# A change to a kernel

A Trainium2 kernel in raw Bass. Each change is traced through the code before it is run; then its result is given, and at the end why.

## The reference

~~~python
import numpy as np
import jax
import jax.numpy as jnp
def _softmax(x, axis=-1):
    return jax.nn.softmax(x, axis=axis)
def _gelu(x):
    return jax.nn.gelu(x, approximate=True)
def _silu(x):
    return jax.nn.silu(x)
def _sigmoid(x):
    return jax.nn.sigmoid(x)
def _layernorm(x, axis=-1, eps=1e-05):
    m = jnp.mean(x, axis=axis, keepdims=True)
    v = jnp.var(x, axis=axis, keepdims=True)
    return (x - m) / jnp.sqrt(v + eps)
def _scatter_add(tgt, idx, src, axis=0):
    return tgt.at[idx].add(src)
def _segment_sum(src, seg, n):
    return jax.ops.segment_sum(src, seg, n)
kernel_name = 'mk_adaln_d1_jaxref_r8_7c9596'
def setup_inputs(seed: int=0):
    np.random.seed(seed)
    _w = jnp.asarray
    def _L0_attn_setup():
        import jax, jax.numpy as jnp
        import numpy as np
        D_MODEL = 128
        N_HEADS = 16
        D_HEAD = D_MODEL // N_HEADS
        B, T = (2, 256)
        EPS = 1e-05
        key = jax.random.key(seed)
        ks = jax.random.split(key, 5)
        s = 1.0 / np.sqrt(D_MODEL)
        return {'x': jax.random.normal(ks[0], (B, T, D_MODEL), dtype=jnp.float32), 'W_q': jax.random.normal(ks[1], (D_MODEL, D_MODEL), dtype=jnp.float32) * s, 'W_k': jax.random.normal(ks[2], (D_MODEL, D_MODEL), dtype=jnp.float32) * s, 'W_v': jax.random.normal(ks[3], (D_MODEL, D_MODEL), dtype=jnp.float32) * s, 'W_o': jax.random.normal(ks[4], (D_MODEL, D_MODEL), dtype=jnp.float32) * s, 'gn_weight': jnp.ones((D_MODEL,), dtype=jnp.float32), 'gn_bias': jnp.zeros((D_MODEL,), dtype=jnp.float32)}
    _L0_attn_in = _L0_attn_setup()
    def _L0_ffn_setup():
        import jax, jax.numpy as jnp
        import numpy as np
        B, S, H = (8, 128, 128)
        FF = 512
        E = 8
        TOP_K = 2
        LN_EPS = 1e-12
        def _layernorm(x, w, b):
            mu = jnp.mean(x, axis=-1, keepdims=True)
            var = jnp.mean(jnp.square(x - mu), axis=-1, keepdims=True)
            return (x - mu) * jax.lax.rsqrt(var + LN_EPS) * w + b
        key = jax.random.key(seed)
        ks = jax.random.split(key, 8)
        sc_h = 1.0 / np.sqrt(H)
        sc_ff = 1.0 / np.sqrt(FF)
        return {'hidden_states': jax.random.normal(ks[0], (B, S, H), jnp.float32), 'router_w': jax.random.normal(ks[1], (E, H), jnp.float32) * sc_h, 'router_b': jnp.zeros((E,), jnp.float32), 'w1': jax.random.normal(ks[2], (E, FF, H), jnp.float32) * sc_h, 'b1': jax.random.normal(ks[3], (E, FF), jnp.float32) * 0.01, 'w2': jax.random.normal(ks[4], (E, H, FF), jnp.float32) * sc_ff, 'b2': jax.random.normal(ks[5], (E, H), jnp.float32) * 0.01, 'ln_w': jnp.ones((H,), jnp.float32), 'ln_b': jnp.zeros((H,), jnp.float32)}
    _L0_ffn_in = _L0_ffn_setup()
    _L0_c = _w((lambda *s: np.random.randn(*s).astype(np.float32) * 0.05)(4, 128))
    _L0_wmod = _w((lambda *s: np.random.randn(*s).astype(np.float32) * 0.05)(128, 6 * 128) * 128 ** (-0.5))
    _d = {'L0_attn_x': _L0_attn_in['x'], 'L0_attn_W_q': _L0_attn_in['W_q'], 'L0_attn_W_k': _L0_attn_in['W_k'], 'L0_attn_W_v': _L0_attn_in['W_v'], 'L0_attn_W_o': _L0_attn_in['W_o'], 'L0_attn_gn_weight': _L0_attn_in['gn_weight'], 'L0_attn_gn_bias': _L0_attn_in['gn_bias'], 'L0_ffn_router_w': _L0_ffn_in['router_w'], 'L0_ffn_router_b': _L0_ffn_in['router_b'], 'L0_ffn_w1': _L0_ffn_in['w1'], 'L0_ffn_b1': _L0_ffn_in['b1'], 'L0_ffn_w2': _L0_ffn_in['w2'], 'L0_ffn_b2': _L0_ffn_in['b2'], 'L0_ffn_ln_w': _L0_ffn_in['ln_w'], 'L0_ffn_ln_b': _L0_ffn_in['ln_b'], 'L0_c': _L0_c, 'L0_wmod': _L0_wmod}
    _x0 = _d['L0_attn_x']
    _d['L0_attn_x'] = jax.random.normal(jax.random.fold_in(jax.random.key(seed), 1), (4, 1024, 128), dtype=_x0.dtype)
    del _x0
    return _d
def reference(L0_attn_x, L0_attn_W_q, L0_attn_W_k, L0_attn_W_v, L0_attn_W_o, L0_attn_gn_weight, L0_attn_gn_bias, L0_ffn_router_w, L0_ffn_router_b, L0_ffn_w1, L0_ffn_b1, L0_ffn_w2, L0_ffn_b2, L0_ffn_ln_w, L0_ffn_ln_b, L0_c, L0_wmod):
    def _L0_attn_ref(x, W_q, W_k, W_v, W_o, gn_weight, gn_bias):
        import jax, jax.numpy as jnp
        import numpy as np
        D_MODEL = 128
        N_HEADS = 16
        D_HEAD = D_MODEL // N_HEADS
        B, T = (2, 256)
        EPS = 1e-05
        b, t, dm = x.shape
        h, dh = (N_HEADS, D_HEAD)
        gammas = 1.0 - 2.0 ** (-5.0 - jnp.arange(h, dtype=jnp.float32))
        q = (x @ W_q.T).reshape(b, t, h, dh)
        k = (x @ W_k.T).reshape(b, t, h, dh)
        v = (x @ W_v.T).reshape(b, t, h, dh)
        idx = jnp.arange(t)
        diff = idx[:, None] - idx[None, :]
        pow_ = jnp.maximum(diff, 0).astype(jnp.float32)
        decay = jnp.where(diff >= 0, gammas[:, None, None] ** pow_, 0.0)
        scale = jnp.sqrt(jnp.float32(dh))
        attn = jnp.einsum('bihd,bjhd->bhij', q, k) * decay[None] / scale
        y = jnp.einsum('bhij,bjhd->bihd', attn, v)
        mean = y.mean(axis=(1, 3), keepdims=True)
        var = y.var(axis=(1, 3), keepdims=True)
        yn = (y - mean) / jnp.sqrt(var + EPS)
        yn = yn.reshape(b, t, dm) * gn_weight + gn_bias
        return yn @ W_o.T
    def _L0_ffn_ref(hidden_states, router_w, router_b, w1, b1, w2, b2, ln_w, ln_b):
        import jax, jax.numpy as jnp
        import numpy as np
        B, S, H = (8, 128, 128)
        FF = 512
        E = 8
        TOP_K = 2
        LN_EPS = 1e-12
        def _layernorm(x, w, b):
            mu = jnp.mean(x, axis=-1, keepdims=True)
            var = jnp.mean(jnp.square(x - mu), axis=-1, keepdims=True)
            return (x - mu) * jax.lax.rsqrt(var + LN_EPS) * w + b
        b, s, h = hidden_states.shape
        flat = hidden_states.reshape(-1, h)
        logits = flat @ router_w.T + router_b
        topk_vals, topk_idx = jax.lax.top_k(logits, TOP_K)
        topk_w = jax.nn.softmax(topk_vals, axis=-1)
        out = jnp.zeros_like(flat)
        n_exp = w1.shape[0]
        for e in range(n_exp):
            cw = jnp.sum(jnp.where(topk_idx == e, topk_w, 0.0), axis=-1)
            y = jax.nn.gelu(flat @ w1[e].T + b1[e], approximate=False)
            y = y @ w2[e].T + b2[e]
            out = out + y * cw[:, None]
        out = out.reshape(b, s, h) + hidden_states
        return _layernorm(out, ln_w, ln_b)
    x = L0_attn_x
    mod = (_silu(L0_c) @ L0_wmod).reshape(L0_c.shape[0], 6, 1, -1)
    sa, ca, ga, sb, cb, gb = (mod[:, 0], mod[:, 1], mod[:, 2], mod[:, 3], mod[:, 4], mod[:, 5])
    ga = (2 * (ga >= 0) - 1) * jnp.maximum(jnp.abs(ga), 0.25)
    gb = (2 * (gb >= 0) - 1) * jnp.maximum(jnp.abs(gb), 0.25)
    h = _layernorm(x, axis=-1) * (1 + ca) + sa
    x = x + ga * _L0_attn_ref(h, L0_attn_W_q, L0_attn_W_k, L0_attn_W_v, L0_attn_W_o, L0_attn_gn_weight, L0_attn_gn_bias)
    h = _layernorm(x, axis=-1) * (1 + cb) + sb
    x = x + gb * _L0_ffn_ref(h, L0_ffn_router_w, L0_ffn_router_b, L0_ffn_w1, L0_ffn_b1, L0_ffn_w2, L0_ffn_b2, L0_ffn_ln_w, L0_ffn_ln_b)
    return x
_drawn_inputs = setup_inputs
def setup_inputs(seed=0):
    import zlib
    import numpy as np
    out = dict(_drawn_inputs(seed))
    spreads = {'L0_attn_gn_weight': (1.0, 0.2),
     'L0_attn_gn_bias': (0.0, 0.312),
     'L0_ffn_router_b': (0.0, 0.371),
     'L0_ffn_ln_w': (1.0, 0.2),
     'L0_ffn_ln_b': (0.0, 0.359)}
    factors = {'L0_ffn_b1': 49.789, 'L0_ffn_b2': 34.184}
    for name, (base, spread) in spreads.items():
        noise = np.random.default_rng([zlib.crc32(name.encode()), seed]).standard_normal(out[name].shape)
        drawn = base * np.exp(spread * noise) if base else spread * noise
        out[name] = jnp.asarray(drawn.astype(out[name].dtype))
    for name, factor in factors.items():
        out[name] = (out[name] * factor).astype(out[name].dtype)
    return out
~~~

## The kernel

This version passes the check below. Parts that the changes do not touch are left out, as marked.

~~~python
from contextlib import ExitStack
import numpy as np
import concourse.bass as bass
from concourse import mybir
F32 = mybir.dt.float32
I32 = mybir.dt.int32
ACT = mybir.ActivationFunctionType
ALU = mybir.AluOpType
AX = mybir.AxisListType
P = 128
HEADS = 16
DH = P // HEADS
BATCHES = 4
# ... lines 14 to 22 stand in the diff
TOKENS = TILES * P
TOP_K = 2
SLOTS = 256
# ... lines 26 to 28 left out
ROW = P + 2
WIDE = 4
RING = 4
STEPS = TOP_K * TOKENS // SLOTS + EXPERTS - 1
ROUNDS = -(-STEPS // RING)
LAST_ROUND = STEPS - RING * (ROUNDS - 1)
EPS = 1e-5
EPS_FFN = 1e-12
STAGES = 15
AB_STEPS = TILES + STAGES
EARLY = 4
# ... lines 40 to 58 stand in the diff
        "token": np.arange(P)[:, None] + P * np.arange(TILES)[None, :],
        "rank": np.tile(np.arange(EXPERTS, 0, -1.0)[None, :], (P, 1)),
        "decay": decay,
    }
    return {k: np.ascontiguousarray(v, np.float32) for k, v in tables.items()}
def plan_tables():
    e = np.arange(EXPERTS)
    tables = {
        "fill": np.tile(SLOTS * np.arange(TOKENS // SLOTS), EXPERTS),
        "upto": (e[None, :] <= e[:, None]).ravel(),
        "step": np.repeat(np.arange(STEPS), EXPERTS),
        "index": np.arange(STEPS),
# ... lines 71 to 76 left out
def offsets(widths):
    at, out = 0, {}
# ... lines 79 to 82 left out
def build(nc, x, weights, consts, experts, plan, out):
# ... lines 84 to 88 left out
    with ExitStack() as ctx:
        def sb(name, cols, parts=P, dtype=F32):
            return ctx.enter_context(nc.sbuf_tensor(name, [parts, cols], dtype))
# ... lines 92 to 95 left out
        def const(name):
            return CONST[:, const_at[name][0]:const_at[name][1]]
        def wgt(name):
            return WGT[:, weight_at[name][0]:weight_at[name][1]]
        X = sb("X", TILES * P)
        YT = sb("YT", TILES * P)
        ROWS = [sb(f"ROWS_{k}", TILES * ROW) for k in range(TOP_K)]
# ... lines 103 to 105 left out
        mean1, rstd1 = sb("mean1", TILES), sb("rstd1", TILES)
# ... lines 107 to 112 left out
        shiftT, scaleT = sb("shiftT", TILES), sb("scaleT", TILES)
        MOD = sb("MOD", BATCHES * 4 * P)
        gate = sb("gate", 2 * BATCHES * P)
        WOG = sb("WOG", BATCHES * P)
# ... lines 117 to 120 left out
        hT = [sb(f"hT_{p}", P) for p in range(2)]
        QK = [sb(f"QK_{p}", 2 * P) for p in range(2)]
        Qm = [sb(f"Qm_{p}", HEADS * P) for p in range(2)]
# ... lines 124 to 132 stand in the diff
        h2t = [sb(f"h2t_{g}", WIDE * P) for g in range(2)]
        BE = TPB * EXPERTS
        route = sb("route", 4 * BE)
        CHOSEN = sb("CHOSEN", BE)
        CHOSEN_BEFORE = sb("CHOSEN_BEFORE", EXPERTS)
        chosen_sum = sb("chosen_sum", EXPERTS)
        topv = sb("topv", 4 * TPB)
        slotf = sb("slotf", TOP_K * TPB)
        SLOT = sb("SLOT", TOP_K * TILES, dtype=I32)
# ... lines 142 to 147 left out
        IN = [sb(f"IN_{r}", NS * ROW) for r in range(RING)]
        EW = [sb(f"EW_{r}", EXPERT_COLS) for r in range(RING)]
        DEST = [sb(f"DEST_{p}", NS, dtype=I32) for p in range(2)]
        INT = [sb(f"INT_{p}", SLOTS) for p in range(2)]
# ... lines 152 to 158 stand in the diff
        BB, QB, KB, YB = bank[0], bank[1], bank[2], bank[3]
        TB = QB[:, 2 * P:3 * P]
        SC = bank[4:8]
# ... lines 162 to 164 left out
        dve_chain, act_step, pool_step, silu_ready = sem("dve_chain"), sem("act_step"), sem("pool_step"), sem("silu_ready")
        tick_done = sem("tick_done")
        var_ready, rstd_ready = sem("var_ready"), sem("rstd_ready")
        mod_ready, mod_read = sem("mod_ready"), sem("mod_read")
        h0_ready, h0T_ready, hT_ready = sem("h0_ready"), sem("h0T_ready"), sem("hT_ready")
        qk_ps, qk_ready, kv_ready, qm_ready = sem("qk_ps"), sem("qk_ready"), sem("kv_ready"), sem("qm_ready")
        qm2_ready = sem("qm2_ready")
        kvs_ready, qd_ready = sem("kvs_ready"), sem("qd_ready")
        sc_ready, p_ready = sem("sc_ready"), sem("p_ready")
        u_ready, um_ready, s_ready = sem("u_ready"), sem("um_ready"), sem("s_ready")
        y_ready, YT_ready = sem("y_ready"), sem("YT_ready")
# ... lines 176 to 196 left out
        def need(eng, s, value):
            if isinstance(value, int) and value <= 0:
                return
            eng.wait_ge(s, value)
        def phases_a_b(eng, step, stage, early=None):
            for t in range(EARLY):
                step(t, t % 2)
                if early:
                    early(t)
            with eng.Fori(EARLY // 2, TPB // 2) as pair:
                step(2 * pair, 0)
                step(2 * pair + 1, 1)
            for t in range(TPB, AB_STEPS):
                if t < TILES:
                    step(t, t % 2)
                if stage:
                    stages(stage, t)
        def stages(stage, t):
            if isinstance(t, int):
# ... lines 216 to 218 left out
        def expert_loop(eng, step):
            for r in range(RING):
                step(r, r)
            with eng.Fori(1, ROUNDS - 1) as turn:
# ... lines 223 to 226 left out
        def cols(tensor, t, n=P):
            return tensor[:, t * n:(t + 1) * n] if isinstance(t, int) else tensor[:, bass.ds(t * n, n)]
        def last_tile(t):
            return isinstance(t, int) and t == TILES - 1
        def near_end(t):
            return isinstance(t, int) and t >= TILES - 2
        @block.sync
        def _(sp):
# ... lines 235 to 261 left out
            sp.wait_ge(scattered, 16 * TOP_K * TILES)
# ... lines 263 to 267 left out
            def load_back(g):
                need(sp, sum_a, g - 3)
                dst = BACK[g % 4].rearrange("p (k n d) -> p k n d", k=TOP_K, d=P)
                for k in range(TOP_K):
                    sp.dma_start(dst[:, k], back_v[g][:, k]).then_inc(back_loaded[g % 4], 16)
# ... lines 273 to 275 left out
            for g in range(TILES // WIDE):
                load_back(g)
            for g in range(TILES // WIDE):
                store(g)
            sp.wait_ge(stored, 16 * TILES // WIDE)
# ... lines 281 to 291 stand in the diff
            nc.gpsimd.memset(pad[:, :, P:ROW], float(NOWHERE)).then_inc(pool_step, 1)
            step = [0]
            def rsqrt(dst, src):
                step[0] += 1
                pool.wait_ge(var_ready, step[0])
                n = dst.shape[1]
                nc.gpsimd.tensor_tensor(dst, src, minus_half[:, 0:n], ALU.pow).then_inc(rstd_ready, 1)
            def rsqrt_tiles(dst, b):
                at = slice(b * TPB, (b + 1) * TPB)
                rsqrt(dst[:, at], var[:, at])
# ... lines 302 to 314 stand in the diff
            def early(t):
                if t + 1 < BATCHES:
                    rsqrt_tiles(rstd1, t + 1)
            def b_stage(b, s):
                if s == 1:
                    rsqrt(gsc[:, 4 * b + 3:4 * b + 4], gsc[:, 4 * b + 2:4 * b + 3])
                if s == 4:
                    rsqrt_tiles(rstd2, b)
                    pool.wait_ge(rstd_ready, BATCHES + 2 * b + 2)
                    at = slice(b * TPB, (b + 1) * TPB)
                    nc.gpsimd.tensor_tensor(mean2[:, at], mean2[:, at], rstd2[:, at], ALU.mult).then_inc(shift2_ready, 1)
                if s >= 11:
                    if s == 11:
                        pool.wait_ge(slot_ready, b + 1)
                        pool.wait_ge(row_ready, 2 * TOP_K * (b + 1))
                    for n in range((s - 11) * TPB // 4, (s - 10) * TPB // 4):
                        t = b * TPB + n
                        for k in range(TOP_K):
                            at = (b * TOP_K + k) * TPB + n
# ... lines 334 to 339 left out
            def send_back(i, r):
# ... lines 341 to 343 left out
                nc.gpsimd.tensor_tensor(tick[:, 0:1], tick[:, 1:2], tick[:, 1:2], ALU.add).then_inc(tick_done, 1)
                for n in range(NS):
                    nc.gpsimd.indirect_dma_start(
                        returned, bass.IndirectOffsetOnAxis(DEST[p][:, n:n + 1], 0),
                        RES[p][:, n * P:(n + 1) * P], None,
                        bounds_check=TOP_K * TOKENS - 1, oob_is_err=False).then_inc(sent_back[p], 16)
# ... lines 350 to 362 left out
        def _(act):
            act.wait_ge(wgt_loaded, 16)
            nc.scalar.activation(silu[:, 0:BATCHES], wgt("cT"), ACT.Exp, scale=-1.0).then_inc(act_step, 1)
            def front(u, p):
                need(act, h0T_ready, u + 1)
                need(act, kv_ready, u - 1)
                nc.scalar.activation(hT[p][:, :], TB[:, 0:P], ACT.Identity, bias=cols(shiftT, u, 1),
# ... lines 370 to 386 stand in the diff
                if isinstance(t, int):
                    stages(b_stage, t)
                if not near_end(t):
                    front(t + 2, p)
                y_back(t)
            def norm_y(g, b):
                act.wait_ge(gn_ready, b + 1)
                need(act, att_ready, g - 1)
                for n in range(WIDE):
                    last = nc.scalar.activation(yn[g % 2][:, n * P:(n + 1) * P], cols(YT, g * WIDE + n), ACT.Identity,
                                                bias=gsc[:, 4 * b:4 * b + 1], scale=gsc[:, 4 * b + 3:4 * b + 4])
                last.then_inc(yn_ready, 1)
            def normalise_x2(b, p):
                act.wait_ge(shift2_ready, b + 1)
                need(act, h2_ready, 2 * (b - 1) + p + 1)
                for n in range(WIDE):
                    t = b * TPB + p * WIDE + n
                    last = nc.scalar.activation(hn[p][:, n * P:(n + 1) * P], cols(X, t), ACT.Identity,
                                                bias=cols(mean2, t, 1), scale=cols(rstd2, t, 1))
                last.then_inc(n2_ready, 1)
            def h2_back(g, p):
                act.wait_ge(h2T_ready, g + 1)
                need(act, lg_ready, g // 2)
                nc.scalar.activation(h2t[p][:, :], BB[:, :], ACT.Copy).then_inc(h2t_ready, 1)
                for k in range(TOP_K):
                    dst = ROWS[k][:, g * WIDE * ROW:(g + 1) * WIDE * ROW].rearrange("p (n d) -> p n d", d=ROW)
# ... lines 413 to 449 left out
            for b in range(BATCHES):
                act.wait_ge(shift_ready, b + 1)
                for g in (2 * b, 2 * b + 1):
                    for n in range(WIDE):
                        t = g * WIDE + n
                        last = nc.scalar.activation(fin[g][:, n * P:(n + 1) * P], ROWS[0][:, t * ROW:t * ROW + P],
                                                    ACT.Identity, bias=cols(mean1, t, 1), scale=cols(rstd1, t, 1))
                    last.then_inc(fin_a, 1)
        @block.tensor
        def _(pe):
            mm = nc.tensor.matmul
            pe.wait_ge(wgt_loaded, 16)
            pe.wait_ge(silu_ready, 1)
            for n in range(2):
                mm(BB[:, n * BATCHES:(n + 1) * BATCHES], wgt("wmod")[:, n * P:(n + 1) * P],
                   silu[:, 2 * BATCHES:3 * BATCHES], start=True, stop=True, skip_group_check=True)\
                    .then_inc(mod_ready, 1)
            for b in range(BATCHES):
                mm(SC[b][:, :], cols(silu_bc, b), wgt("wmod")[:, 2 * P:6 * P],
                   start=True, stop=True).then_inc(mod_ready, 1)
            def transpose_in(u, p):
                need(pe, h0_ready, u + 1)
# ... lines 472 to 522 stand in the diff
                pe.wait_ge(yn_ready, g + 1)
                if p == 0:
                    need(pe, rank_read, b)
                else:
                    pe.wait_ge(x2_ready, g)
                for n in range(WIDE):
                    last = mm(BB[:, n * P:(n + 1) * P], yn[p][:, n * P:(n + 1) * P], cols(WOG, b), start=True,
                              stop=True, skip_group_check=True)
                last.then_inc(att_ready, 1)
            def h2_transpose(b, p):
# ... lines 533 to 538 left out
                for n in range(WIDE):
                    at = slice(n * P, (n + 1) * P)
                    last = nc.tensor.transpose(BB[:, at], h2[p][:, at], const("ident"))
                last.then_inc(h2T_ready, 1)
            def b_stage(b, s):
# ... lines 544 to 552 left out
                if s == 8:
                    pe.wait_ge(h2t_ready, 2 * b + 2)
                    for t in range(TPB):
                        at = t % WIDE * P
                        last = mm(BB[:, t * EXPERTS:(t + 1) * EXPERTS], h2t[t // WIDE][:, at:at + P], wgt("rwT"),
                                  start=True, stop=True, skip_group_check=True)
                    last.then_inc(lg_ready, 1)
                if s == 10:
# ... lines 561 to 563 left out
                    mm(BB[:, 0:BE], const("before"), CHOSEN[:, :], start=True, stop=False, skip_group_check=True)
                    tiles = lambda ap, n: ap.unsqueeze(1).broadcast_to((P, n, EXPERTS))
                    for n in range(TPB - 1):
                        mm(BB[:, (n + 1) * EXPERTS:BE], const("ones"),
                           tiles(CHOSEN[:, n * EXPERTS:(n + 1) * EXPERTS], TPB - 1 - n), start=False, stop=False,
                           skip_group_check=True)
                    last = mm(BB[:, 0:BE], const("ones"), tiles(CHOSEN_BEFORE[:, :], TPB), start=False, stop=True,
                              skip_group_check=True)
                    last.then_inc(rank_ready, 1)
# ... lines 573 to 582 stand in the diff
            pe.wait_ge(total_ready, BATCHES)
            mm(bank[6][:, 0:EXPERTS], const("ones"), CHOSEN_BEFORE[:, :], start=True, stop=True)\
                .then_inc(count_ready, 1)
            pe.wait_ge(plan_ready, 3)
            def transpose_rows(r):
                for n in range(NS):
                    last = nc.tensor.transpose(bank[4 + r % 2][:, n * P:(n + 1) * P], IN[r][:, n * ROW:n * ROW + P],
                                               const("ident"))
                last.then_inc(inT_ps, 1)
# ... lines 592 to 599 left out
            def second_layer(i, r):
                p = r % 2
                need(pe, res_ready, i - 1)
                for n in range(NS):
                    for f in range(FC):
                        if n == 0:
                            need(pe, hid_ready, i * FC + f + 1)
                        last = mm(bank[6 + p][:, n * P:(n + 1) * P], HID[f][:, n * P:(n + 1) * P],
                                  EW[r][:, FF + f * P:FF + (f + 1) * P], start=(f == 0), stop=(f == FC - 1),
                                  skip_group_check=True)
                last.then_inc(moe_ready, 1)
# ... lines 611 to 630 left out
        def _(dve):
# ... lines 632 to 637 left out
            def moments(stats, mean, variance, tmp, eps, sign=1.0):
# ... lines 639 to 645 left out
                v.scalar_tensor_tensor(out=variance, in0=tmp, scalar=0.25, in1=variance, op0=ALU.mult,
                                       op1=ALU.add).then_inc(var_ready, 1)
# ... lines 648 to 656 left out
            def first_stats(b):
                dve.wait_ge(x_loaded[b], 16)
                for t in range(b * TPB, (b + 1) * TPB):
                    last = v.bn_stats(cols(stat, t, 6), cols(X, t))
                link(last)
                at = slice(b * TPB, (b + 1) * TPB)
                moments(stat[:, b * TPB * 6:(b + 1) * TPB * 6], mean1[:, at], var[:, at], half[:, at], EPS)
# ... lines 664 to 667 left out
            v.tensor_scalar(scaleT[:, :].rearrange("p (b t) -> p b t", b=BATCHES), per_batch(ca), 1.0, None,
                            ALU.add).then_inc(mod_read, 1)
            mod = MOD[:, :].rearrange("p (b k d) -> p b k d", b=BATCHES, k=4)
            three = lambda tensor: tensor[:, 0:BATCHES * P].rearrange("p (b d) -> p b d", b=BATCHES)
            spread = lambda ap: ap.unsqueeze(1).broadcast_to((P, BATCHES, P))
            def clamp_gate(k):
                g = mod[:, :, k, :]
                hi = gate[:, BATCHES * P:].rearrange("p (b d) -> p b d", b=BATCHES)
                link(v.scalar_tensor_tensor(out=hi, in0=g, scalar=-1.0, in1=g, op0=ALU.mult, op1=ALU.max))
                link(v.tensor_scalar(hi, hi, 0.25, None, ALU.max))
                link(v.tensor_scalar(three(gate), g, 0.0, 2.0, ALU.is_ge, ALU.mult))
                link(v.scalar_tensor_tensor(out=gate[:, 0:BATCHES * P], in0=gate[:, 0:BATCHES * P], scalar=-1.0,
                                            in1=gate[:, BATCHES * P:], op0=ALU.add, op1=ALU.mult))
            def early(t):
                if t + 1 < BATCHES:
                    first_stats(t + 1)
                else:
                    dve.wait_ge(mod_read, 2 + BATCHES)
                    clamp_gate(0)
                    link(v.tensor_tensor(three(WOG), three(gate), spread(wgt("woT")), ALU.mult))
                    link(v.tensor_scalar(mod[:, :, 2, :], mod[:, :, 2, :], 1.0, None, ALU.add))
                    for k in range(TOP_K):
                        dst = ROWS[k][:, :].rearrange("p (t d) -> p t d", d=ROW)[:, :, P]
                        link(v.tensor_scalar(dst, const("token"), float(k * TOKENS), None, ALU.add))
                    dve.wait_ge(rstd_ready, BATCHES)
            def normalise(u, p):
                need(dve, h0T_ready, u - 1)
                v.tensor_scalar(h0[p][:, :], cols(X, u), cols(mean1, u, 1), cols(rstd1, u, 1), ALU.subtract,
                                ALU.mult).then_inc(h0_ready, 1)
# ... lines 697 to 733 stand in the diff
                    y_stats(TILES - 1)
                dve.wait_ge(ystat_ready, (b + 1) * TPB)
                ys = ystat[:, b * TPB * 6:(b + 1) * TPB * 6].rearrange("p (n s) -> p n s", s=3)
# ... lines 737 to 739 left out
                v.tensor_reduce(mean_c, mu, AX.X, ALU.add)
                link(v.tensor_tensor(sq, mu, mu, ALU.mult))
                v.tensor_scalar(mean_c, mean_c, 1.0 / (2 * TPB), None, ALU.mult)
                link(v.scalar_tensor_tensor(out=sq, in0=sq, scalar=P / 2.0, in1=m2, op0=ALU.mult, op1=ALU.add))
                link(v.tensor_reduce(square_c, sq, AX.X, ALU.add))
                v.tensor_scalar(square_c, square_c, 1.0 / SEQ, None, ALU.mult).then_inc(gmean_ready, 1)
            mean_h, square_h, var_h, rstd_h = [lambda b, n=n: gsc[:, 4 * b + n:4 * b + n + 1] for n in range(4)]
            def head_variance(b):
# ... lines 748 to 752 left out
                v.tensor_scalar(var_h(b), var_h(b), EPS, None, ALU.add).then_inc(var_ready, 1)
            def norm_affine(b):
                dve.wait_ge(rstd_ready, BATCHES + 2 * b + 1)
                link(v.tensor_scalar(rstd_h(b), rstd_h(b), wgt("gn_w"), None, ALU.mult))
                link(v.tensor_tensor(mean_h(b), mean_h(b), rstd_h(b), ALU.mult))
                v.tensor_scalar(mean_h(b), mean_h(b), -1.0, wgt("gn_b"), ALU.mult, ALU.add).then_inc(gn_ready, 1)
            def residual(b, p):
# ... lines 760 to 762 left out
                v.tensor_tensor(x4, BB[:, :], x4, ALU.add).then_inc(x2_ready, 1)
# ... lines 764 to 794 left out
            def first_choice(b):
                dve.wait_ge(lg_ready, b + 1)
                v.tensor_tensor(te(0), BB[:, 0:BE].rearrange("p (t e) -> p t e", e=EXPERTS), over(wgt("r_b")),
                                ALU.add).then_inc(lg_read, 1)
# ... lines 799 to 808 left out
            def weights_and_slots(b):
# ... lines 810 to 812 left out
                v.tensor_tensor(te(0), BB[:, 0:BE].rearrange("p (t e) -> p t e", e=EXPERTS),
                                over(const("region")), ALU.add).then_inc(rank_read, 1)
# ... lines 815 to 823 left out
                v.tensor_copy(SLOT[:, b * TOP_K * TPB:(b + 1) * TOP_K * TPB], slotf[:, :]).then_inc(slot_ready, 1)
                link(v.tensor_reduce(chosen_sum[:, :], CHOSEN[:, :].rearrange("p (t e) -> p e t", e=EXPERTS), AX.X,
                                     ALU.add))
                v.tensor_tensor(CHOSEN_BEFORE[:, :], CHOSEN_BEFORE[:, :], chosen_sum[:, :], ALU.add)\
                 .then_inc(total_ready, 1)
            def b_stage(b, s):
# ... lines 830 to 833 left out
                if s in (3, 4):
                    residual(b, s - 3)
# ... lines 836 to 842 stand in the diff
                dve.wait_ge(mod_ready, 3 + b)
                v.tensor_copy(MOD[:, b * 4 * P:(b + 1) * 4 * P], SC[b][:, :]).then_inc(mod_read, 1)
            keys_values(0, 0)
            dve.wait_ge(decay_loaded, 16)
            phases_a_b(dve, step, b_stage, early)
            dve.wait_ge(count_ready, 1)
            dve.wait_ge(plan_loaded, 16)
            at, work = 0, {}
            for name, n in [("count", EXPERTS), ("steps", EXPERTS), ("upto", EXPERTS), ("end", EXPERTS),
                            ("past", STEPS * EXPERTS), ("spent", STEPS * EXPERTS), ("expert", STEPS),
                            ("start", STEPS), ("used", STEPS), ("skip", STEPS), ("begun", EXPERTS * (TOKENS // SLOTS))]:
                work[name] = plan_w[:, at:at + n]
# ... lines 855 to 894 left out
            def take_dest(i, r):
# ... lines 896 to 909 left out
                last.then_inc(res_ready, 1)
# ... lines 911 to 919 left out
            def add_results(g):
                dve.wait_ge(back_loaded[g % 4], 16 * TOP_K * (g // 4 + 1))
# ... lines 922 to 925 left out
                v.tensor_tensor(h, four(back[:, 0:half_of]), four(back[:, half_of:]), ALU.add).then_inc(sum_a, 1)
                dve.wait_ge(sum_a, g + 1)
                v.tensor_tensor(rows, h, rows, ALU.add).then_inc(sum_b, 1)
# ... lines 929 to 936 left out
            def shift(b):
                at = slice(b * TPB, (b + 1) * TPB)
                dve.wait_ge(rstd_ready, 3 * BATCHES + b + 1)
                v.scalar_tensor_tensor(out=mean1[:, at], in0=mean1[:, at], scalar=-1.0, in1=rstd1[:, at],
                                       op0=ALU.mult, op1=ALU.mult).then_inc(shift_ready, 1)
            def scale(b):
                for g in (2 * b, 2 * b + 1):
                    dve.wait_ge(fin_a, g + 1)
                    v.tensor_tensor(four(fin[g]), four(fin[g]), all4(cols(LNW, b)), ALU.mult).then_inc(fin_b, 1)
# ... lines 946 to 988 left out
~~~

## The check

Each version is built for the chip and then run in the instruction-level simulator with its race detector on. The run must end, and the outputs must be finite and agree with the reference within bounds. A version can fail by a data race, a semaphore race, a deadlock, NaN or inf, wrong values, a read of memory that it has not written, or a refusal by the build. The simulator fills memory that was never written with NaN and refuses most reads of bytes that still belong to an earlier tile.

## Change 1, to the kernel above

~~~diff
--- before.py
+++ after.py
@@ -14,9 +14,13 @@
 SEQ = 1024
 TILES = BATCHES * SEQ // P
 TPB = SEQ // P
+C = 64
+CPT = P // C
 GROUPS = 4
 HPG = HEADS // GROUPS
-LANE = 32 + DH
+HALF = HEADS // 2
+POOL_HEADS = 10
+LANE = 64 + DH
 EXPERTS = 8
 FF = 512
 FC = FF // P
@@ -40,19 +44,20 @@
 def shape_constants():
     gamma = 1.0 - 2.0 ** (-5.0 - np.arange(HEADS, dtype=np.float64))
     head = np.arange(P) // DH
-    j, i = np.arange(P)[:, None], np.arange(P)[None, :]
+    j, i = np.arange(C)[:, None], np.arange(C)[None, :]
     decay = np.where(i >= j, gamma[:, None, None] ** np.maximum(i - j, 0), 0.0) / np.sqrt(DH)
-    decay = decay.transpose(1, 0, 2).reshape(P, HEADS * P)
-    last = np.arange(TILES) % TPB == TPB - 1
+    decay = np.tile(decay.transpose(1, 0, 2).reshape(C, HEADS * C), (CPT, 1))
+    qdec = np.tile(gamma[head][:, None] ** (i + 1) / np.sqrt(DH), (1, CPT))
+    chunk = np.arange(TILES * CPT)
     tables = {
         "ident": np.eye(P),
         "same_head": (head[:, None] == head[None, :]),
         "head_mean": (head[:, None] == head[None, :]) / DH,
-        "qdec": gamma[head][:, None] ** (i + 1) / np.sqrt(DH),
-        "kdec": gamma[head][None, :] ** (P - 1 - j),
+        "qdec": qdec,
+        "qdec_first": np.where(np.arange(P)[None, :] < C, 0.0, qdec),
+        "kdec": np.tile(gamma[head][None, :] ** (C - 1 - j), (CPT, 1)),
         "of_head": (head[:, None] == np.arange(HEADS)[None, :]),
-        "carry": np.where(last[None, :], 0.0, gamma[head][:, None] ** P),
-        "keep": np.tile(1.0 - last[None, :], (P, 1)),
+        "carry": np.where(chunk[None, :] % (TPB * CPT) == 0, 0.0, gamma[head][:, None] ** C),
         "before": (np.arange(P)[:, None] < np.arange(P)[None, :]),
         "ones": np.ones((P, P)),
         "region": np.tile(REGION * np.arange(EXPERTS)[None, :], (P, 1)),
@@ -124,9 +129,9 @@
         Qd = [sb(f"Qd_{p}", P) for p in range(2)]
         V = [sb(f"V_{p}", GROUPS * HPG * LANE) for p in range(2)]
         Kd = [sb(f"Kd_{p}", P) for p in range(2)]
-        PR = [sb(f"PR_{p}", HEADS * P) for p in range(2)]
-        UM = sb("UM", P)
-        STATE = [sb(f"STATE_{p}", P) for p in range(2)]
+        PR = [sb(f"PR_{p}", HEADS * C) for p in range(2)]
+        UM = sb("UM", CPT * P)
+        STATE = [sb(f"STATE_{n}", GROUPS * 64) for n in range(2 * CPT)]
         yn = [sb(f"yn_{g}", WIDE * P) for g in range(2)]
         hn = [sb(f"hn_{g}", WIDE * P) for g in range(2)]
         h2 = [sb(f"h2_{g}", WIDE * P) for g in range(2)]
@@ -152,7 +157,7 @@
         HID = [sb(f"HID_{f}", SLOTS) for f in range(FC)]
         RES = [sb(f"RES_{p}", SLOTS) for p in range(2)]
         tick = sb("tick", 2)
-        BACK = [PR[r // 2][:, r % 2 * TOP_K * WIDE * P:(r % 2 + 1) * TOP_K * WIDE * P] for r in range(4)]
+        BACK = [buffer[:, 0:TOP_K * WIDE * P] for buffer in PR + V]
         fin = [Qm[g // 4][:, g % 4 * WIDE * P:(g % 4 + 1) * WIDE * P] for g in range(TILES // WIDE)]
         fstat = sb("fstat", TILES * 6)
         bank = [ctx.enter_context(nc.psum_tensor(f"bank{n}", [P, 512], F32)) for n in range(8)]
@@ -281,11 +286,12 @@
         @block.gpsimd
         def _(pool):
             nc.gpsimd.memset(minus_half[:, :], -0.5).then_inc(pool_step, 1)
-            nc.gpsimd.memset(STATE[0][:, :], 0.0).then_inc(pool_step, 1)
+            for n in range(2 * CPT):
+                nc.gpsimd.memset(STATE[n][:, :], 0.0).then_inc(pool_step, 1)
             nc.gpsimd.memset(CHOSEN_BEFORE[:, :], 0.0).then_inc(pool_step, 1)
             nc.gpsimd.memset(tick[:, :], 0.0).then_inc(pool_step, 1)
             nc.gpsimd.memset(PADDING[:, :], 0.0).then_inc(pool_step, 1)
-            pool.wait_ge(pool_step, 5)
+            pool.wait_ge(pool_step, 8)
             for p in range(2):
                 nc.gpsimd.memset(V[p][:, :], 0.0).then_inc(pool_step, 1)
             pad = PADDING[:, :].rearrange("p (n d) -> p n d", d=ROW)
@@ -302,13 +308,15 @@
             rsqrt_tiles(rstd1, 0)
             def queries(u, p):
                 need(pool, qk_ready, u + 1)
-                need(pool, sc_ready, GROUPS * (u - 1))
-                nc.gpsimd.tensor_tensor(Qm[p][:, 0:HEADS // 2 * P].rearrange("p (h i) -> p h i", i=P),
-                                        QK[p][:, 0:P].unsqueeze(1).broadcast_to((P, HEADS // 2, P)),
-                                        const("of_head")[:, 0:HEADS // 2].unsqueeze(2)
-                                        .broadcast_to((P, HEADS // 2, P)), ALU.mult).then_inc(qm_ready, 1)
+                need(pool, sc_ready, 2 * (u - 1))
+                nc.gpsimd.tensor_tensor(Qm[p][:, 0:POOL_HEADS * P].rearrange("p (h i) -> p h i", i=P),
+                                        QK[p][:, 0:P].unsqueeze(1).broadcast_to((P, POOL_HEADS, P)),
+                                        const("of_head")[:, 0:POOL_HEADS].unsqueeze(2)
+                                        .broadcast_to((P, POOL_HEADS, P)), ALU.mult).then_inc(qm_ready, 1)
                 need(pool, y_ready, u - 1)
-                nc.gpsimd.tensor_tensor(Qd[p][:, :], QK[p][:, 0:P], const("qdec"), ALU.mult).then_inc(qd_ready, 1)
+                first = isinstance(u, int) and u % TPB == 0
+                nc.gpsimd.tensor_tensor(Qd[p][:, :], QK[p][:, 0:P], const("qdec_first" if first else "qdec"),
+                                        ALU.mult).then_inc(qd_ready, 1)
             def a_step(t, p):
                 if not last_tile(t):
                     queries(t + 1, 1 - p)
@@ -370,17 +378,22 @@
                                      scale=cols(scaleT, u, 1)).then_inc(hT_ready, 1)
             def queries_keys(u, p):
                 need(act, qk_ps, u + 1)
-                need(act, sc_ready, GROUPS * (u - 1))
+                need(act, sc_ready, 2 * (u - 1))
                 need(act, qd_ready, u - 1)
                 nc.scalar.activation(QK[p][:, :], QB[:, 0:2 * P], ACT.Copy).then_inc(qk_ready, 1)
                 need(act, qk_ready, u + 1)
-                for h in range(HEADS // 2, HEADS):
+                for h in range(POOL_HEADS, HEADS):
                     last = nc.scalar.activation(Qm[p][:, h * P:(h + 1) * P], QK[p][:, 0:P], ACT.Copy,
                                                 scale=const("of_head")[:, h:h + 1])
                 last.then_inc(qm2_ready, 1)
             def y_back(t):
                 need(act, y_ready, t + 1)
-                nc.scalar.activation(cols(YT, t), YB[:, 0:P], ACT.Copy).then_inc(YT_ready, 1)
+                for g in range(GROUPS):
+                    for c in range(CPT):
+                        src = YB[64 * (g % 2) + 32 * c:64 * (g % 2) + 32 * (c + 1), g // 2 * C:(g // 2 + 1) * C]
+                        dst = cols(YT[32 * g:32 * (g + 1), :], 2 * t + c, C)
+                        last = nc.scalar.activation(dst, src, ACT.Copy)
+                last.then_inc(YT_ready, 1)
             def step(t, p):
                 if not last_tile(t):
                     queries_keys(t + 1, 1 - p)
@@ -472,51 +485,67 @@
                 need(pe, hT_ready, u)
                 need(pe, qk_ready, u)
                 nc.tensor.transpose(TB, h0[p][:, :], const("ident")).then_inc(h0T_ready, 1)
-            def project(u, p):
+            def project_qk(u, p):
                 need(pe, hT_ready, u + 1)
                 need(pe, qk_ready, u)
                 mm(QB[:, 0:P], wgt("wqT"), hT[p][:, :], start=True, stop=True)
                 mm(QB[:, P:2 * P], wgt("wkT"), hT[p][:, :], start=True, stop=True, skip_group_check=True)\
                     .then_inc(qk_ps, 1)
+            def project_kv(u, p):
                 need(pe, kvs_ready, u)
-                need(pe, um_ready, u - 1)
+                need(pe, um_ready, u)
                 mm(KB[:, 0:2 * P], hT[p][:, :], WGT[:, weight_at["wvT"][0]:weight_at["wkT2"][1]],
                    start=True, stop=True, skip_group_check=True).then_inc(kv_ready, 1)
             def scores(t, p):
                 need(pe, qm_ready, t + 1)
-                for g in range(GROUPS):
-                    if g == GROUPS // 2:
+                q = Qm[p][:, :].rearrange("p (h i) -> p h i", i=P)
+                for s in range(2):
+                    if s == 1:
                         need(pe, qm2_ready, t + 1)
-                    need(pe, p_ready, GROUPS * (t - 1) + g + 1)
-                    mm(SC[g][:, :], QK[p][:, P:2 * P], Qm[p][:, g * HPG * P:(g + 1) * HPG * P], start=True,
-                       stop=True).then_inc(sc_ready, 1)
+                    need(pe, p_ready, 2 * (t - 2) + s + 1)
+                    for c in range(CPT):
+                        at = slice(c * C, (c + 1) * C)
+                        last = mm(SC[2 * p + s][at, :], QK[p][:, P + c * C:P + (c + 1) * C],
+                                  q[:, s * HALF:(s + 1) * HALF, at], start=True, stop=True)
+                    last.then_inc(sc_ready, 1)
             def state_update(t, p):
-                need(pe, kvs_ready, min(t + 2, TILES) if isinstance(t, int) else t + 2)
+                need(pe, kvs_ready, t + 1)
                 need(pe, um_ready, t)
-                values = V[p][:, :].rearrange("p (h c) -> p h c", c=LANE)[:, :, 0:DH]
-                mm(KB[:, 2 * P:3 * P], Kd[p][:, :], values, start=True, stop=True, skip_group_check=True)\
-                    .then_inc(u_ready, 1)
+                values = V[p][:, :].rearrange("p (h c) -> p h c", c=LANE)
+                for c in range(CPT):
+                    last = mm(KB[:, (2 + c) * P:(3 + c) * P], Kd[p][:, :], values[:, :, 32 * c:32 * c + DH],
+                              start=True, stop=True, skip_group_check=True)
+                last.then_inc(u_ready, 1)
             def outputs(t, p):
                 need(pe, YT_ready, t)
                 need(pe, qd_ready, t + 1)
-                need(pe, s_ready, t)
-                mm(YB[:, 0:P], STATE[p][:, :], Qd[p][:, :], start=True, stop=False, skip_group_check=True)
-                need(pe, p_ready, GROUPS * (t + 1))
+                need(pe, s_ready, 2 * t + 1)
+                out_at = lambda g: (slice(64 * (g % 2), 64 * (g % 2 + 1)), slice(g // 2 * C, (g // 2 + 1) * C))
+                for c in range(CPT):
+                    for g in range(GROUPS):
+                        rows, at = out_at(g)
+                        mm(YB[rows, at], STATE[2 * p + c][:, 64 * g:64 * (g + 1)], Qd[p][:, c * C:(c + 1) * C],
+                           start=(c == 0), stop=False, skip_group_check=True)
                 for a in range(HPG):
                     for g in range(GROUPS):
-                        at, h = g * HPG * LANE + 32 * a, g * HPG + a
-                        last = mm(YB[32 * g:32 * (g + 1), 0:P], V[p][:, at:at + 32], PR[p][:, h * P:(h + 1) * P],
+                        if a == 0 and g % 2 == 0:
+                            need(pe, p_ready, 2 * t + g // 2 + 1)
+                        rows, at = out_at(g)
+                        col, h = g * HPG * LANE + 64 * a, g * HPG + a
+                        last = mm(YB[rows, at], V[p][:, col:col + 64], PR[p][:, h * C:(h + 1) * C],
                                   start=False, stop=(a == HPG - 1), skip_group_check=True)
                 last.then_inc(y_ready, 1)
             def step(t, p):
                 if not last_tile(t):
-                    project(t + 1, 1 - p)
+                    project_qk(t + 1, 1 - p)
+                state_update(t, p)
                 scores(t, p)
+                if not last_tile(t):
+                    project_kv(t + 1, 1 - p)
                 if not near_end(t):
                     transpose_in(t + 2, p)
                 if isinstance(t, int):
                     stages(b_stage, t)
-                state_update(t, p)
                 outputs(t, p)
             def attend(b, p):
                 g = 2 * b + p
@@ -573,10 +602,11 @@
             pe.wait_ge(const_loaded, 16)
             pe.wait_ge(mod_read, 2)
             transpose_in(0, 0)
-            project(0, 0)
+            project_qk(0, 0)
+            project_kv(0, 0)
             transpose_in(1, 1)
             pe.wait_ge(mod_read, 2 + BATCHES)
-            pe.wait_ge(pool_step, 8)
+            pe.wait_ge(pool_step, 11)
             phases_a_b(pe, step, None)
             for t in range(TILES, AB_STEPS):
                 stages(b_stage, t)
@@ -697,37 +727,49 @@
             def keys_values(u, p):
                 need(dve, y_ready, u - 1)
                 need(dve, kv_ready, u + 1)
-                v.tensor_copy(V[p][:, :].rearrange("p (h c) -> p h c", c=LANE)[:, :, 0:DH],
-                              KB[:, 0:P].rearrange("p (h d) -> p h d", d=DH))
+                for c in range(CPT):
+                    rows = slice(c * C, (c + 1) * C)
+                    v.tensor_copy(V[p][rows, :].rearrange("p (h c) -> p h c", c=LANE)[:, :, 32 * c:32 * c + DH],
+                                  KB[rows, 0:P].rearrange("p (h d) -> p h d", d=DH))
                 v.tensor_tensor(Kd[p][:, :], KB[:, P:2 * P], const("kdec"), ALU.mult).then_inc(kvs_ready, 1)
             def mask(t, p):
-                for g in range(GROUPS):
-                    need(dve, sc_ready, GROUPS * t + g + 1)
-                    if g == 0:
+                for s in range(2):
+                    need(dve, sc_ready, 2 * t + s + 1)
+                    if s == 0:
                         need(dve, y_ready, t - 1)
-                    at = slice(g * HPG * P, (g + 1) * HPG * P)
-                    v.tensor_tensor(PR[p][:, at], SC[g][:, :], const("decay")[:, at], ALU.mult).then_inc(p_ready, 1)
+                    at = slice(s * HALF * C, (s + 1) * HALF * C)
+                    v.tensor_tensor(PR[p][:, at], SC[2 * p + s][:, :], const("decay")[:, at], ALU.mult)\
+                     .then_inc(p_ready, 1)
             def state(t, p):
                 need(dve, u_ready, t + 1)
-                need(dve, s_ready, t)
-                v.scalar_tensor_tensor(out=UM[:, :], in0=KB[:, 2 * P:3 * P], scalar=cols(const("keep"), t, 1),
-                                       in1=const("same_head"), op0=ALU.mult, op1=ALU.mult).then_inc(um_ready, 1)
-                need(dve, um_ready, t + 1)
-                need(dve, y_ready, t)
-                v.scalar_tensor_tensor(out=STATE[1 - p][:, :], in0=STATE[p][:, :], scalar=cols(const("carry"), t, 1),
-                                       in1=UM[:, :], op0=ALU.mult, op1=ALU.add).then_inc(s_ready, 1)
+                need(dve, s_ready, 2 * t)
+                v.tensor_tensor(UM[:, :].rearrange("p (c d) -> p c d", c=CPT),
+                                KB[:, 2 * P:4 * P].rearrange("p (c d) -> p c d", c=CPT),
+                                const("same_head").unsqueeze(1).broadcast_to((P, CPT, P)), ALU.mult)\
+                 .then_inc(um_ready, 1)
+                for c in range(CPT):
+                    if c == 0:
+                        need(dve, um_ready, t + 1)
+                        need(dve, y_ready, t)
+                    else:
+                        need(dve, s_ready, 2 * t + 1)
+                    view = lambda n: STATE[n][:, :].rearrange("p (g d) -> p g d", d=64)[:, :, 32 * (n % 2):32 * (n % 2 + 1)]
+                    v.scalar_tensor_tensor(out=view((2 * p + c + 1) % 4), in0=view(2 * p + c),
+                                           scalar=cols(const("carry"), 2 * t + c, 1),
+                                           in1=UM[:, c * P:(c + 1) * P].rearrange("p (g d) -> p g d", d=32),
+                                           op0=ALU.mult, op1=ALU.add).then_inc(s_ready, 1)
             def y_stats(t):
                 v.bn_stats(cols(ystat, t, 6), cols(YT, t)).then_inc(ystat_ready, 1)
             def step(t, p):
+                if not near_end(t):
+                    normalise(t + 2, p)
+                state(t, p)
+                need(dve, YT_ready, t)
+                mask(t, p)
                 if not last_tile(t):
                     keys_values(t + 1, 1 - p)
-                if not near_end(t):
-                    normalise(t + 2, p)
-                need(dve, YT_ready, t)
-                mask(t, p)
                 if not (isinstance(t, int) and t == 0):
                     y_stats(t - 1)
-                state(t, p)
             def head_moments(b):
                 if b == BATCHES - 1:
                     dve.wait_ge(YT_ready, TILES)
@@ -836,7 +878,7 @@
                 if s in (5, 6):
                     hidden(b, s - 5)
             dve.wait_ge(rstd_ready, 1)
-            dve.wait_ge(pool_step, 8)
+            dve.wait_ge(pool_step, 11)
             normalise(0, 0)
             normalise(1, 1)
             for b in range(BATCHES):
~~~

### Trace

1. Diff by hunk.
- Constants: C=64, CPT=2, HALF=8, POOL_HEADS=10, LANE 40→72.
- Tables: `decay` becomes [128,1024]; `qdec` and `kdec` are per chunk; `qdec_first` is new; `carry` has 64 columns; `keep` goes.
- Buffers: PR 2048→1024 columns, UM 256, four STATE of 256, V 640→1152, BACK from PR+V.
- Pool: four STATE memsets, `pool_step` 8 and 11, `queries` makes 10 heads, Qd uses `qdec_first` for some tiles.
- ACT: heads 10..15, `sc_ready` at 2 per tile, `y_back` in eight 32-partition copies.
- PE: `project` is split, `scores` alternates bank pairs, `state_update` makes two products in KB, `outputs` writes 64-row by 64-column blocks of YB.
- DVE: `keys_values` and `state` per chunk, `mask` per half of the heads, with a new order in `step`.

2. Space and BACK. PR loses 8192 B, V gains 4096, UM gains 512, STATE gains 3072, and the decay table loses 4096 against 512 for `qdec_first`. The sum falls. BACK takes columns 0:1024 of PR (1024) and V (1152), both long enough.

3. Memset counts. Pool issues 1+4+1+1+1 = 8, then V twice and pad: 11. Both waits agree with this, and PE and DVE wait for 11 before tile 0's operands are used.

4. V and its windows. Head h sits at 72h for chunk 0's rows and 72h+32 for chunk 1's. The window is `col = g*HPG*LANE + 64*a`, 64 wide. Head a lands at 8a and 32+8a; for a=3 it ends at 64. The previous head's chunk 1 block ends 32 before 72a, while the window starts at most 24 before it, so no neighbour enters. The last window ends at 864+192+64=1120, below 1152. YB row 64(g%2)+32c+8a+d, column 64(g//2)+i is what `y_back` reads into YT rows 32g, column block 2t+c. The layout agrees.

5. Scores. K slice of 64 columns gives M=64 at partition 0 or 64. The moving operand is 8×64=512 columns, one bank. Bank 2p+s was last read by mask(t-2); `need(pe, p_ready, 2 * (t - 2) + s + 1)` covers that read. Heads 0..9 come with `qm_ready`, heads 10..15 with `qm2_ready` before s=1. Qm reuse waits `sc_ready` 2(u-1), which is scores(u-2) complete.

6. KB. project_kv(t+1) waits `um_ready` t+1, so DVE's read of columns 256:512 by state(t) is finished, and `kvs_ready` t+1 for the other half. state_update(t) waits `kvs_ready` t+1. No engine touches the bank beside PE here.

7. STATE buffers. At tile t, c=0 writes index 2p+1 from 2p; c=1 writes (2p+2)%4, the other parity's first. outputs(t) waits `s_ready` 2t+1: index 2p was finished at count 2t, 2p+1 at 2t+1. The c=1 write needs outputs(t-1) finished, given by `need(dve, y_ready, t)`. Each n writes columns 32*(n%2) of a 64 block, the remainder staying zero from the memset. This closes.

8. Circular waits? PE at tile t: project_qk(t+1), state_update(t), scores(t), project_kv(t+1), outputs(t). DVE: state(t), mask(t), keys_values(t+1). state(t) needs u_ready t+1 and y_ready t, both earlier in PE's stream. project_kv(t+1) needs um_ready t+1, issued by DVE before anything needing kv_ready t+2. outputs(t) needs p_ready 2t+2, from mask(t), which waits only scores(t), y_ready t-1 and YT_ready t. For t=0, 5 and 31 the chain advances.

9. Accumulation in YB. The loop is
`for c in range(CPT): for g in range(GROUPS): ... start=(c == 0)`.
Do four starts share a bank safely? Run it:
- c=0,g=0: rows 0:64, columns 0:64, start. Bits of quadrants 0,1 clear over the bank, then columns 0:64 set.
- c=0,g=1: rows 64:128, columns 0:64, start. Same for quadrants 2,3.
- c=0,g=2: rows 0:64, columns 64:128, start. Under the Trainium skill's PSUM page, a first matmul clears the bits over the whole 2 KiB bank for each quadrant written, so columns 0:64 lose their bits while keeping data.
- c=0,g=3: the same in quadrants 2,3.
- c=1,g=0: start=False on columns 0:64, bits clear: it overwrites. Its stationary STATE[2p+1] has zero columns 0:32 in the block, so rows 0:32 become 0.
Chunk 0's `STATE[2p]` term for groups 0 and 1 is lost. Groups 2 and 3 keep theirs, their bits being the last set. The PR products afterwards add properly. Thus heads 0..7 lose the past of all earlier chunks in the first 64 tokens of each tile other than a batch's first. `skip_group_check=True` stands on each matmul, so the values are finite and wrong.

10. Batch edge. `carry` is 0 at chunks 16, 32, 48, so the old batch's state leaves only after that chunk; the first chunk relies on `qdec_first`. Its choice is
`first = isinstance(u, int) and u % TPB == 0`.
The loop is `eng.Fori(EARLY // 2, TPB // 2)`: pair 2 and 3, t = 4..7 in registers. a_step(7) calls queries(8) with u a register, so `first` is False and plain `qdec` is used. The STATE entering chunk 16 is batch 0's final one, nonzero. Tile 8's first 64 tokens take batch 0's past, surviving step 9 in heads 8..15. u=16 and 24 are plain ints and are right; u=0 starts with zero STATE. Pool's own call of the phase loop is in left-out lines; step 9 does not depend on it.

11. Remaining ACT and DVE work. `y_back` reads YB after `y_ready`, and outputs(t+1) waits `YT_ready` t+1, so PE does not meet it in the bank. Starts at 0/32/64/96 with 32 partitions are quadrant-aligned. The two `tensor_copy` of `keys_values` are followed by the Kd operation whose increment signals both; the printed code leaned on this order before with one copy. VectorE's queue is strict FIFO and the Trainium skill says the next operation, when not held early, follows the pipe drain; no data is exchanged among the three, and no defect follows from these lines.

12. Weighing. No deadlock, overrun or unwritten read appears. Step 9 is certain on every schedule and alters 15/16 of first-half chunks-in-tile region for half the heads in every batch except the opening tiles (7 of 8 tiles); step 10 adds a batch leak. The per-head normalisation does not restore a missing term, and the gate's magnitude is at least 0.25. The forecast is finite wrong values.

Verdict before the run: it gives wrong values (chance of passing: 4 in 100).

### Result

The version gave wrong values.

~~~text
output 0 (4, 1024, 128): relative error 1.100e-01 (under 2e-2 is asked for); farthest at (1, 23, 115): 0.4341486692428589 for -1.2196940183639526
~~~

## Trying a fix

Steps 9 and 10 already found both faults. The 1.100e-01 fits step 9's widespread loss; (1, 23, 115) lies in tile 8's first chunk, step 10's leak. `outputs` needs one start per row half and no incoming state product at each batch's first chunk.

~~~diff
--- before.py
+++ after.py
@@ -522,9 +522,10 @@
                 need(pe, s_ready, 2 * t + 1)
                 out_at = lambda g: (slice(64 * (g % 2), 64 * (g % 2 + 1)), slice(g // 2 * C, (g // 2 + 1) * C))
-                for c in range(CPT):
+                first = int(isinstance(t, int) and t % TPB == 0)
+                for c in range(first, CPT):
                     for g in range(GROUPS):
                         rows, at = out_at(g)
                         mm(YB[rows, at], STATE[2 * p + c][:, 64 * g:64 * (g + 1)], Qd[p][:, c * C:(c + 1) * C],
-                           start=(c == 0), stop=False, skip_group_check=True)
+                           start=(c == first and g < 2), stop=False, skip_group_check=True)
                 for a in range(HPG):
                     for g in range(GROUPS):
~~~

Groups 0 and 1 clear the bits of all four quadrants; groups 2 and 3 then overwrite without erasing their bits. Tiles 0, 8, 16 and 24 reach `outputs` as plain ints, so the old state is skipped there; the second chunk's product writes zeros into the first chunk's rows. No wait or count changes, and no space is added. The remaining risk is a smaller value error hidden under these two. Chance of passing: 90 in 100.

The patched version passed the check.

The pass fits both faults, but no run tested the two patched lines apart, so the share of each in 1.100e-01 stays unmeasured; the patched version was not run on a chip. The patch cures both: no start clears a block still accumulating, and a batch's first chunk skips the old state. It gives up only the use of `qdec_first`, whose zeroed columns `outputs` no longer reads. If Pool's call, which is left out, uses that loop, the bounds of `Fori(EARLY // 2, TPB // 2)` are another place for the second mend.

## Why change 1 failed

The Trainium skill's PSUM page gives the deciding rule: a starting matmul clears the written-bits of the whole 2 KiB bank in the quadrants that it writes. The second rule is that a Python type test holds only where the loop is unrolled, so a register trip takes the other table.

Before the change, one start covered `YB[:, 0:P]`, and `carry` and `keep` emptied the state on a batch's last tile.

A chip would be harmed: it follows the same bit rule without an error, and the table choice is made at build.

The trace in hindsight. The forecast was right. Step 9 decided it, and step 10 found the second fault; the patched version has neither. Step 12's "15/16 of first-half chunks-in-tile region" is false: the carried term is wrongly dropped in the first chunk of 7 of every 8 tiles, 28 of 32, for heads 0..7. Step 10 rests on Pool's call of the phase loop, which is left out. Step 11 has the order rule for the copies before `kvs_ready` the wrong way round: an operation that is not held may start before the earlier one has finished, and a held one waits for every earlier Vector instruction. Its conclusion stands, since the Kd operation reads `KB` from partition 0 after a copy that read it from partition 64, and that change of start quadrant holds it until both copies are done.

To carry over. When one PSUM output is split into column blocks of a bank, follow the written-bits through each start in issue order and check that no block still accumulating is cleared. When a batch-boundary case is picked by `isinstance(u, int)`, check that no register loop trip, with its look-ahead, reaches a boundary index.
